# Projection stage: the V product split into two halves placed around the next block's transposes, on the tensor and scalar engines

A Trainium2 kernel in raw Bass, reviewed for correctness before it was run.

## The reference

~~~python
import numpy as np
import jax
import jax.numpy as jnp
def _softmax(x, axis=-1):
    return jax.nn.softmax(x, axis=axis)
def _gelu(x):
    return jax.nn.gelu(x, approximate=True)
def _silu(x):
    return jax.nn.silu(x)
def _sigmoid(x):
    return jax.nn.sigmoid(x)
def _layernorm(x, axis=-1, eps=1e-05):
    m = jnp.mean(x, axis=axis, keepdims=True)
    v = jnp.var(x, axis=axis, keepdims=True)
    return (x - m) / jnp.sqrt(v + eps)
def _scatter_add(tgt, idx, src, axis=0):
    return tgt.at[idx].add(src)
def _segment_sum(src, seg, n):
    return jax.ops.segment_sum(src, seg, n)
kernel_name = 'mk_seq_preln_d1_jaxref_r4_00af31'
def setup_inputs(seed: int=0):
    np.random.seed(seed)
    _w = jnp.asarray
    def _L0_attn_setup():
        import jax, jax.numpy as jnp
        import numpy as np
        EMBED_DIM = 256
        NUM_HEADS = 16
        HEAD_DIM = EMBED_DIM // NUM_HEADS
        INV_SCALE = float(HEAD_DIM) ** 0.5
        key = jax.random.key(seed)
        ks = jax.random.split(key, 9)
        E = EMBED_DIM
        s = 1.0 / np.sqrt(E)
        x = jax.random.normal(ks[0], (2, 512, E), dtype=jnp.float32)
        Wq = jax.random.uniform(ks[1], (E, E), jnp.float32, -s, s)
        bq = jax.random.uniform(ks[2], (E,), jnp.float32, -s, s)
        Wk = jax.random.uniform(ks[3], (E, E), jnp.float32, -s, s)
        bk = jax.random.uniform(ks[4], (E,), jnp.float32, -s, s)
        Wv = jax.random.uniform(ks[5], (E, E), jnp.float32, -s, s)
        bv = jax.random.uniform(ks[6], (E,), jnp.float32, -s, s)
        Wo = jax.random.uniform(ks[7], (E, E), jnp.float32, -s, s)
        bo = jax.random.uniform(ks[8], (E,), jnp.float32, -s, s)
        return {'x': x, 'Wq': Wq, 'bq': bq, 'Wk': Wk, 'bk': bk, 'Wv': Wv, 'bv': bv, 'Wo': Wo, 'bo': bo}
    _L0_attn_in = _L0_attn_setup()
    def _L0_ffn_setup():
        import jax, jax.numpy as jnp
        import numpy as np
        DIM = 256
        def _reference_tuple_inner(x, W_r, W_k, W_v, mu_r, mu_k):
            B, T, C = x.shape
            x_prev = jnp.concatenate([jnp.zeros((B, 1, C), x.dtype), x[:, :-1, :]], axis=1)
            xr = mu_r * x + (1.0 - mu_r) * x_prev
            xk = mu_k * x + (1.0 - mu_k) * x_prev
            r = jax.nn.sigmoid(jnp.einsum('btc,dc->btd', xr, W_r))
            k = jnp.einsum('btc,dc->btd', xk, W_k)
            k_act = jnp.square(jax.nn.relu(k))
            out = r * jnp.einsum('btc,dc->btd', k_act, W_v)
            new_state = x[:, -1, :]
            return (out, new_state)
        key = jax.random.key(seed)
        ks = jax.random.split(key, 6)
        B, T, C = (8, 512, DIM)
        x = jax.random.normal(ks[0], (B, T, C), dtype=jnp.float32)
        s = 1.0 / np.sqrt(C)
        W_r = jax.random.uniform(ks[1], (C, C), jnp.float32, -s, s)
        W_k = jax.random.uniform(ks[2], (C, C), jnp.float32, -s, s)
        W_v = jax.random.uniform(ks[3], (C, C), jnp.float32, -s, s)
        mu_r = jax.random.uniform(ks[4], (C,), jnp.float32)
        mu_k = jax.random.uniform(ks[5], (C,), jnp.float32)
        return {'x': x, 'W_r': W_r, 'W_k': W_k, 'W_v': W_v, 'mu_r': mu_r, 'mu_k': mu_k}
    _L0_ffn_in = _L0_ffn_setup()
    _d = {'L0_attn_x': _L0_attn_in['x'], 'L0_attn_Wq': _L0_attn_in['Wq'], 'L0_attn_bq': _L0_attn_in['bq'], 'L0_attn_Wk': _L0_attn_in['Wk'], 'L0_attn_bk': _L0_attn_in['bk'], 'L0_attn_Wv': _L0_attn_in['Wv'], 'L0_attn_bv': _L0_attn_in['bv'], 'L0_attn_Wo': _L0_attn_in['Wo'], 'L0_attn_bo': _L0_attn_in['bo'], 'L0_ffn_W_r': _L0_ffn_in['W_r'], 'L0_ffn_W_k': _L0_ffn_in['W_k'], 'L0_ffn_W_v': _L0_ffn_in['W_v'], 'L0_ffn_mu_r': _L0_ffn_in['mu_r'], 'L0_ffn_mu_k': _L0_ffn_in['mu_k']}
    _x0 = _d['L0_attn_x']
    _d['L0_attn_x'] = jax.random.normal(jax.random.fold_in(jax.random.key(seed), 1), (4, 2048, 256), dtype=_x0.dtype)
    del _x0
    return _d
def reference(L0_attn_x, L0_attn_Wq, L0_attn_bq, L0_attn_Wk, L0_attn_bk, L0_attn_Wv, L0_attn_bv, L0_attn_Wo, L0_attn_bo, L0_ffn_W_r, L0_ffn_W_k, L0_ffn_W_v, L0_ffn_mu_r, L0_ffn_mu_k):
    def _L0_attn_ref(x, Wq, bq, Wk, bk, Wv, bv, Wo, bo):
        import jax, jax.numpy as jnp
        import numpy as np
        EMBED_DIM = 256
        NUM_HEADS = 16
        HEAD_DIM = EMBED_DIM // NUM_HEADS
        INV_SCALE = float(HEAD_DIM) ** 0.5
        B, N, C = x.shape
        H, D = (NUM_HEADS, HEAD_DIM)
        q = (x @ Wq.T + bq).reshape(B, N, H, D).transpose(0, 2, 1, 3)
        k = (x @ Wk.T + bk).reshape(B, N, H, D).transpose(0, 2, 1, 3)
        v = (x @ Wv.T + bv).reshape(B, N, H, D).transpose(0, 2, 1, 3)
        logits = jnp.einsum('bhnd,bhmd->bhnm', q, k) * INV_SCALE
        attn = jax.nn.softmax(logits, axis=-1)
        h = jnp.einsum('bhnm,bhmd->bhnd', attn, v)
        concat_h = h.transpose(0, 2, 1, 3).reshape(B, N, C)
        return concat_h @ Wo.T + bo
    def _L0_ffn_ref(x, W_r, W_k, W_v, mu_r, mu_k):
        import jax, jax.numpy as jnp
        import numpy as np
        DIM = 256
        def _reference_tuple_inner(x, W_r, W_k, W_v, mu_r, mu_k):
            B, T, C = x.shape
            x_prev = jnp.concatenate([jnp.zeros((B, 1, C), x.dtype), x[:, :-1, :]], axis=1)
            xr = mu_r * x + (1.0 - mu_r) * x_prev
            xk = mu_k * x + (1.0 - mu_k) * x_prev
            r = jax.nn.sigmoid(jnp.einsum('btc,dc->btd', xr, W_r))
            k = jnp.einsum('btc,dc->btd', xk, W_k)
            k_act = jnp.square(jax.nn.relu(k))
            out = r * jnp.einsum('btc,dc->btd', k_act, W_v)
            new_state = x[:, -1, :]
            return (out, new_state)
        return _reference_tuple_inner(x, W_r, W_k, W_v, mu_r, mu_k)[0]
    x = L0_attn_x
    x = x + _L0_attn_ref(_layernorm(x, axis=-1), L0_attn_Wq, L0_attn_bq, L0_attn_Wk, L0_attn_bk, L0_attn_Wv, L0_attn_bv, L0_attn_Wo, L0_attn_bo)
    x = x + _L0_ffn_ref(_layernorm(x, axis=-1), L0_ffn_W_r, L0_ffn_W_k, L0_ffn_W_v, L0_ffn_mu_r, L0_ffn_mu_k)
    return x
_drawn_inputs = setup_inputs
def setup_inputs(seed=0):
    import zlib
    import numpy as np
    out = dict(_drawn_inputs(seed))
    spreads = {}
    factors = {'L0_attn_bk': 8.0, 'L0_attn_bv': 2.824, 'L0_ffn_W_r': 3.229, 'L0_ffn_mu_r': 6.508}
    for name, (base, spread) in spreads.items():
        noise = np.random.default_rng([zlib.crc32(name.encode()), seed]).standard_normal(out[name].shape)
        drawn = base * np.exp(spread * noise) if base else spread * noise
        out[name] = jnp.asarray(drawn.astype(out[name].dtype))
    for name, factor in factors.items():
        out[name] = (out[name] * factor).astype(out[name].dtype)
    return out
~~~

## The kernel before

This version passed the check below.

Parts that the change does not touch are left out, as marked.

~~~python
from contextlib import ExitStack
import concourse.bass as bass
from concourse import mybir
F32 = mybir.dt.float32
BF16 = mybir.dt.bfloat16
I32 = mybir.dt.int32
ALU = mybir.AluOpType
ACT = mybir.ActivationFunctionType
AX = mybir.AxisListType
P = 128
B, N, C, H = 4, 2048, 256, 16
D = C // H
KH = C // P
TB = 512
TT = TB // P
BLOCKS = B * N // TB
BPB = N // TB
G = 4
UNITS = B * H // G
QB = N // TB
ITS = UNITS * QB
CH = N // P
KB = N // TB
PARTS = 3
PAIRS = ((0, 0), (1, 0), (2, 0), (0, 1), (1, 1), (0, 2))
SR = len(PAIRS) * D
MR = SR + PARTS
QRING = 4
OUTPUTS = 2 * G
STORES = 4 + 4
SCALE = float(D) ** 0.5
EPS = 1e-5
RSQRT_SEED = float(0x5F3759DF)
DMA = 16
class Steps:
    CREDIT = 2
# ... lines 37 to 42 left out
    def done_alone(self, eng):
        eng.sem_inc(self.sem, 1)
    def value(self, block, name):
        return (block + self.CREDIT) * len(self.names) + self.names.index(name) + 1
    def wait(self, eng, block, name):
        eng.wait_ge(self.sem, self.value(block, name))
LN_STEPS = ([f"stats{t}" for t in range(TT)] + ["all stats"] + [f"meanvar{t}" for t in range(TT)] +
            ["eps", "shift", "seed"] + [f"newton{n}{s}" for n in range(3) for s in "abc"] +
# ... lines 51 to 53 left out
def layernorm(dve, steps, blk, x, xn, stats, mv, w, ready=None):
    ve, half, y, t, z = (w[:, n, :] for n in range(5))
    for n in range(TT):
        if ready:
# ... lines 58 to 65 left out
    steps.wait(dve, blk, "eps")
    steps.done(dve.tensor_scalar(half.bitcast(I32), ve.bitcast(I32), 1, None, ALU.logical_shift_right))
    steps.wait(dve, blk, "shift")
    steps.done(dve.tensor_scalar(y.bitcast(I32), half.bitcast(I32), -1.0, RSQRT_SEED, ALU.mult, ALU.add))
    last = "seed"
    for n in range(3):
# ... lines 72 to 87 left out
class AttendInputs:
    K_INC, Q_INC, V_INC = DMA * len(PAIRS), DMA * len(PAIRS), DMA
    def __init__(self, ctx, nc, q_d, k_d, v_d):
        self.q_d, self.k_d, self.v_d = q_d, k_d, v_d
        self.ks = ctx.enter_context(nc.sbuf_tensor("a_ks", [MR, 2, G, N], BF16))
        self.qs = ctx.enter_context(nc.sbuf_tensor("a_qs", [MR, QRING, G * TB], BF16))
        self.v_in = ctx.enter_context(nc.sbuf_tensor("a_vin", [P, 2, CH, G * D], F32))
        self.s_k = ctx.enter_context(nc.semaphore("a_s_k"))
        self.s_q = ctx.enter_context(nc.semaphore("a_s_q"))
        self.s_v = ctx.enter_context(nc.semaphore("a_s_v"))
        self.s_wr = [ctx.enter_context(nc.semaphore(f"p_s_wr{s}")) for s in range(2)]
# ... lines 99 to 123 left out
class MixInputs:
    HH = H // KH
    N_IN = (HH + 2) * KH
    W = H * N // P
    NW = 4 + 3 + 1
    def __init__(self, ctx, nc, x, num_d, den_d, rden_d, bv, woT, bo, wrT, wkT, wvT, mu_r, mu_k):
        def sb(name, shape):
            return ctx.enter_context(nc.sbuf_tensor(name, shape, F32))
        def sem(name):
            return ctx.enter_context(nc.semaphore(name))
        def two(name, shape):
            return [sb(f"m_{name}{s}", shape) for s in range(2)]
        self.x_v = x.rearrange("b (m t p) c -> (b m) p t c", p=P, t=TT)
        self.num_d, self.den_d, self.rden_d = num_d, den_d, rden_d
        self.weights = {"o": woT, "r": wrT, "k": wkT, "v": wvT}
        self.columns = {"bv": bv, "mr": mu_r, "mk": mu_k}
        self.bo = bo
        self.w_sb = {n: sb(f"m_w{n}", [P, KH, C]) for n in "orkv"}
        self.col = {n: sb(f"m_{n}", [P, KH]) for n in ("bv", "mr", "mk")}
        self.bo_sb = sb("m_bo", [P, C])
        self.x_sb = two("x", [P, TT, C])
        self.num, self.rden, self.hT = (two(n, [P, KH, TB]) for n in ("num", "rden", "hT"))
        self.den, self.inv = sb("m_den", [P, B, self.W]), sb("m_inv", [P, B, self.W])
        self.o_sb = sb("a_o", [P, TB])
        self.s_w, self.s_gate, self.s_inv = sem("m_s_w"), sem("m_s_gate"), sem("m_s_inv")
        self.s_den, self.s_rden = ([sem(f"m_s_{n}{seq}") for seq in range(B)] for n in ("den", "rden"))
        self.s_in = [sem(f"m_s_in{s}") for s in range(2)]
        self.s_num = sem("a_s_out")
        self.ln = Steps(sem("m_s_ln"), ["x10", "x11"] + LN_STEPS)
        self.pf = Steps(sem("m_s_pf"), ["proj0", "proj"])
        self.gf = Steps(sem("m_s_gf"), ["h0", "h1", "xb"])
        self.af = Steps(sem("m_s_af"), ["bias0", "bias1"])
    def by_seq(self, t, seq):
        return t[seq].rearrange("h (a w) -> (h a) w", w=self.W)
    def load_constants(self, sp):
        for n, src in self.weights.items():
            sp.dma_start(self.w_sb[n][:, :, :], src.rearrange("(k p) n -> p k n", p=P)).then_inc(self.s_w, DMA)
        for n, src in self.columns.items():
            sp.dma_start(self.col[n][:, :], src).then_inc(self.s_w, DMA)
        sp.dma_start(self.bo_sb[:, :], self.bo.rearrange("(o c) -> o c", o=1).to_broadcast([P, C])
                     ).then_inc(self.s_w, DMA)
    def load_sums(self, sp, seq):
        sp.dma_start(self.den[:, seq, :], self.by_seq(self.den_d, seq)).then_inc(self.s_den[seq], DMA)
    def invert(self, dve, seq):
        dve.wait_ge(self.s_den[seq], DMA)
        dve.reciprocal(self.inv[:, seq, :], self.den[:, seq, :]).then_inc(self.s_inv, 1)
    def store_inverse(self, sp, seq):
        sp.wait_ge(self.s_inv, seq + 1)
        sp.dma_start(self.by_seq(self.rden_d, seq), self.inv[:, seq, :]).then_inc(self.s_rden[seq], DMA)
    def load(self, sp, blk, n):
        s = n % 2
        self.gf.wait(sp, blk - 2, "xb")
        self.ln.wait(sp, blk - 2, "x11")
        settle(sp, self.s_gate)
        tok = bass.ds(blk * TB, TB)
        for k in range(KH):
            sp.dma_start(self.num[s][:, k, :], self.num_d[k * P:(k + 1) * P, tok]).then_inc(self.s_in[s], DMA)
            for h in range(self.HH):
                sp.dma_start(self.rden[s][h * D:(h + 1) * D, k, :],
                             self.rden_d[blk // BPB, k * self.HH + h:k * self.HH + h + 1,
                                         bass.ds((blk % BPB) * TB, TB)].to_broadcast([D, TB])
                             ).then_inc(self.s_in[s], DMA)
            sp.dma_start(self.x_sb[s][:, 2 * k:2 * k + 2, :], self.x_v[blk, :, 2 * k:2 * k + 2, :]
                         ).then_inc(self.s_in[s], DMA)
    def heads(self, pool, blk, n):
        s = n % 2
        pool.wait_ge(self.s_in[s], DMA * self.N_IN * (blk // 2 + 1))
        for k in range(KH):
            self.pf.wait(pool, blk - 2, "proj")
            self.gf.done(pool.tensor_tensor(self.hT[s][:, k, :], self.num[s][:, k, :],
                                            self.rden[s][:, k, :], ALU.mult))
        self.gf.done(pool.tensor_tensor(self.x_sb[s][:, :, :], self.x_sb[s][:, :, :],
                                        self.bo_sb[:, :].unsqueeze(1).to_broadcast([P, TT, C]), ALU.add))
    def add_bias(self, ac, blk, n):
        for k in range(KH):
            self.gf.wait(ac, blk, f"h{k}")
            self.af.done(ac.activation(self.hT[n % 2][:, k, :], self.hT[n % 2][:, k, :], ACT.Identity,
                                       bias=self.col["bv"][:, k:k + 1]))
def stage_project(nc, psum, x, wqT, wkT, wvT, bq, bk, q_d, k_d, v_d, ahead):
    with ExitStack() as ctx:
        def sb(name, shape, dt):
            return ctx.enter_context(nc.sbuf_tensor(name, shape, dt))
        def sem(name):
            return ctx.enter_context(nc.semaphore(name))
        ident = sb("p_ident", [P, P], F32)
        w_sb = {n: sb(f"p_w{n}", [P, KH, C], F32) for n in "qkv"}
        bias = {n: sb(f"p_b{n}", [P, KH], F32) for n in "qk"}
        x_sb = [sb(f"p_x{s}", [P, TT, C], F32) for s in range(2)]
        xn = [sb(f"p_xn{s}", [P, TT, C], F32) for s in range(2)]
        xnT = [sb(f"p_xnT{s}", [P, KH, TB], F32) for s in range(2)]
        full = [sb(f"p_full{s}", [P, 4, TB], F32) for s in range(2)]
        rest = [sb(f"p_rest{s}", [P, 4, TB], F32) for s in range(2)]
        parts = [sb(f"p_parts{s}", [P, 4, PARTS, TB], BF16) for s in range(2)]
        v_sb = [sb(f"p_v{s}", [P, TT, C], F32) for s in range(2)]
        stats = sb("p_stats", [P, TT, 6], F32)
        mv = sb("p_mv", [P, TT, 2], F32)
        work = sb("p_work", [P, 5, TT], F32)
        s_w = sem("p_s_w")
        s_id = sem("p_s_id")
        s_gate = sem("p_s_gate")
        s_x = [sem(f"p_s_x{s}") for s in range(2)]
        s_wr = ahead.s_wr
        jobs = [("q", 0), ("q", 1), ("k", 0), ("k", 1)]
        ln = Steps(sem("p_s_ln"), LN_STEPS)
        pe = Steps(sem("p_s_pe"), [f"{n}{h}" for n, h in jobs] + ["v0", "v1"])
        pt = Steps(sem("p_s_pt"), ["turned0", "turned1"])
        act = Steps(sem("p_s_act"), ["xnT0", "xnT1"])
        av = Steps(sem("p_s_av"), [f"{s}{n}{h}" for n, h in jobs for s in ("full_", "part0_")] + ["v0", "v1"])
        spl = Steps(sem("p_s_spl"), [f"{s}{n}{h}" for n, h in jobs for s in ("rest_", "part1_", "part2_")])
        x_v = x.rearrange("b (m t p) c -> (b m) p t c", p=P, t=TT)
        block = ctx.enter_context(nc.Block())
        @block.sync
        def _(sp):
            def load(s, blk):
                sp.dma_start(x_sb[s][:, :, :], x_v[blk, :, :, :]).then_inc(s_x[s], DMA)
            def store(s, blk):
                av.wait(sp, blk, "v1")
                settle(sp, s_gate)
                seq, tb = blk // BPB, blk % BPB
                for n in range(4):
                    sp.dma_start(v_d[seq * 4 + n, :, bass.ds(tb * TT, TT), :],
                                 v_sb[s][:, :, n * G * D:(n + 1) * G * D]).then_inc(s_wr[s], DMA)
                for j, (n, h) in enumerate(jobs):
                    spl.wait(sp, blk, f"part2_{n}{h}")
                    settle(sp, s_gate)
                    dst = (q_d[blk, h] if n == "q" else
                           k_d[seq, h, :, :, bass.ds(tb * TB, TB)])
                    sp.dma_start(dst.rearrange("a p t -> p a t"), parts[s][:, j, :, :]).then_inc(s_wr[s], DMA)
            for s in range(2):
                sp.sem_inc(s_wr[s], DMA)
                load(s, s)
            for n, src in (("q", wqT), ("k", wkT), ("v", wvT)):
                sp.dma_start(w_sb[n][:, :, :], src.rearrange("(k p) n -> p k n", p=P)).then_inc(s_w, DMA)
            for n, src in (("q", bq), ("k", bk)):
                sp.dma_start(bias[n][:, :], src).then_inc(s_w, DMA)
            with sp.Fori(0, BLOCKS // 2 - 1) as turn:
                for s in range(2):
                    blk = turn * 2 + s
                    ln.wait(sp, blk, f"norm{TT - 1}")
                    settle(sp, s_gate)
                    load(s, blk + 2)
                    store(s, blk)
            for s in range(2):
                blk = BLOCKS - 2 + s
                av.wait(sp, blk - 1, "v1")
                settle(sp, s_gate)
                ahead.first(sp, s)
                store(s, blk)
        @block.gpsimd
        def _(pool):
            make_identity(pool, ident, s_id)
        @block.vector
        def _(dve):
            ln.start(dve)
            spl.start(dve)
            def norm(blk, s, turn):
                dve.wait_ge(s_x[s], DMA * (turn + 1))
                layernorm(dve, ln, blk, x_sb[s], xn[s], stats, mv, work)
            def pair(turn, last):
                for s in range(2):
                    blk = turn * 2 + s
                    if not (last and s):
                        norm(blk + 1, 1 - s, turn + s)
                    for j, (n, h) in enumerate(jobs):
                        av.wait(dve, blk, f"part0_{n}{h}")
                        spl.done(dve.tensor_tensor(rest[s][:, j, :], full[s][:, j, :],
                                                   parts[s][:, j, 0, :], ALU.subtract))
                        spl.wait(dve, blk, f"rest_{n}{h}")
                        spl.done(dve.tensor_copy(parts[s][:, j, 1, :], rest[s][:, j, :]))
                        spl.wait(dve, blk, f"part1_{n}{h}")
                        spl.done(dve.tensor_tensor(parts[s][:, j, 2, :], rest[s][:, j, :],
                                                   parts[s][:, j, 1, :], ALU.subtract))
            norm(0, 0, 0)
            with dve.Fori(0, BLOCKS // 2 - 1) as turn:
                pair(turn, False)
            pair(BLOCKS // 2 - 1, True)
        @block.tensor
        def _(te):
            pe.start(te)
            pt.start(te)
            te.wait_ge(s_id, 2)
            def turned(blk, s):
                act.wait(te, blk - 1, "xnT1")
                for t in range(TT):
                    ln.wait(te, blk, f"norm{t}")
                    for h in range(KH):
                        m = te.transpose(psum[:, h, t * P:(t + 1) * P], xn[s][:, t, h * P:(h + 1) * P],
                                         ident[:, :])
                        if t == TT - 1:
                            pt.done(m)
            def pair(turn, last):
                for s in range(2):
                    blk = turn * 2 + s
                    act.wait(te, blk, "xnT1")
                    for j, (n, h) in enumerate(jobs):
                        av.wait(te, blk - 1, f"part0_{n}{h}")
                        for k in range(KH):
                            m = te.matmul(psum[:, 2 + j, :], w_sb[n][:, k, h * P:(h + 1) * P],
                                          xnT[s][:, k, :], start=(k == 0), stop=(k == KH - 1))
                        pe.done(m)
                    if not (last and s):
                        turned(blk + 1, 1 - s)
                    av.wait(te, blk - 1, "v1")
                    for t in range(TT):
                        o = psum[:, 6 + t // 2, (t % 2) * C:(t % 2 + 1) * C]
                        for k in range(KH):
                            m = te.matmul(o, xnT[s][:, k, t * P:(t + 1) * P], w_sb["v"][:, k, :],
                                          start=(k == 0), stop=(k == KH - 1))
                        if t % 2:
                            pe.done(m)
            turned(0, 0)
            te.wait_ge(s_w, DMA * 5)
            with te.Fori(0, BLOCKS // 2 - 1) as turn:
                pair(turn, False)
            pair(BLOCKS // 2 - 1, True)
        @block.scalar
        def _(ac):
            act.start(ac)
            av.start(ac)
            ac.wait_ge(s_w, DMA * 5)
            def keep_turned(blk, s):
                for h in range(KH):
                    pt.wait(ac, blk, f"turned{h}")
                    act.done(ac.copy(xnT[s][:, h, :], psum[:, h, :]))
            def pair(turn, last):
                for s in range(2):
                    blk = turn * 2 + s
                    ac.wait_ge(s_wr[s], DMA * (STORES * turn + 1))
                    for j, (n, h) in enumerate(jobs):
                        pe.wait(ac, blk, f"{n}{h}")
                        av.done(ac.activation(full[s][:, j, :], psum[:, 2 + j, :], ACT.Identity,
                                              bias=bias[n][:, h:h + 1]))
                        av.done(ac.activation(parts[s][:, j, 0, :], psum[:, 2 + j, :], ACT.Identity,
                                              bias=bias[n][:, h:h + 1]))
                    if not (last and s):
                        keep_turned(blk + 1, 1 - s)
                    for t in range(0, TT, 2):
                        pe.wait(ac, blk, f"v{t // 2}")
                        av.done(ac.copy(v_sb[s][:, t:t + 2, :].rearrange("p t c -> p (t c)"),
                                        psum[:, 6 + t // 2, :]))
            keep_turned(0, 0)
            with ac.Fori(0, BLOCKS // 2 - 1) as turn:
                pair(turn, False)
            pair(BLOCKS // 2 - 1, True)
def stage_attend(nc, psum, num_d, den_d, inputs, ahead):
    LEAD = CH + 5
    AHEAD = LEAD - CH
    ST, O, RING = 0, 4, 5
    NRING, TURN_AT, TURN_KB = 3, CH - AHEAD + 2, 2
    IDLE = 6 * KB + 2
    SLOTS = CH * KB + 2
    FIRST = LEAD * KB + 2
    with ExitStack() as ctx:
        def sb(name, shape, dt):
            return ctx.enter_context(nc.sbuf_tensor(name, shape, dt))
        def sem(name):
            return ctx.enter_context(nc.semaphore(name))
        ks, qs, v_in = inputs.ks, inputs.qs, inputs.v_in
        v_st = sb("a_vst", [P, CH, G, 32], F32)
        p_sb = sb("a_p", [P, 2, G, TB], F32)
        o_sb = ahead.o_sb
        ident = sb("a_ident", [P, P], BF16)
        mx = sb("a_mx", [P, G * TT, KB], F32)
        m = sb("a_m", [P, G * TT], F32)
        m_rest = sb("a_mrest", [P, G * TT], F32)
        m_parts = sb("a_mparts", [P, PARTS, G * TT], BF16)
        m_rows = sb("a_mrows", [PARTS * G * TT, P], BF16)
        s_id = sem("a_s_id")
        s_one = sem("a_s_one")
        s_k, s_q, s_v = inputs.s_k, inputs.s_q, inputs.s_v
        s_vc = sem("a_s_vc")
        s_st = sem("a_s_st")
        s_exp = sem("a_s_exp")
        s_sp = sem("a_s_sp")
        s_mx = sem("a_s_mx")
        s_ch = sem("a_s_ch")
        s_mr = sem("a_s_mr")
        s_pv = sem("a_s_pv")
        s_oe = sem("a_s_oe")
        s_out = ahead.s_num
        s_te, s_gate = sem("a_s_te"), sem("a_s_gate")
        K_INC, Q_INC, V_INC = inputs.K_INC, inputs.Q_INC, inputs.V_INC
        M_INC, OUT_INC = DMA * PARTS, DMA * OUTPUTS
        CHAIN = 5
        def stream(it, c):
            late = c >= CH - AHEAD
            return it + 1 + late, (c + AHEAD) % CH
        TURN_TILE = TURN_AT * KB + TURN_KB
        TURN = TURN_TILE + 1
        def slot(it, n):
            return FIRST + SLOTS * it + n, RING + (FIRST + n) % NRING
        def tile(it, c, kb):
            n = c * KB + kb
            return slot(it, n + (n >= IDLE) + (n >= TURN_TILE))
        def taken(c, kb):
            return 1 + (c * KB + kb == IDLE - 1)
        SKIPPED = TURN_TILE - (CH - AHEAD) * KB
        BEFORE = range(-AHEAD, CH)
        block = ctx.enter_context(nc.Block())
        @block.sync
        def _(sp):
            def rows(it):
                sp.wait_ge(s_mx, NRING + slot(it - 1, TURN)[0] + 1)
                settle(sp, s_gate)
                for a in range(PARTS):
                    sp.dma_start(qs[SR + a:SR + a + 1, it % QRING, :].rearrange("o (n p) -> o n p", p=P),
                                 m_rows[a * G * TT:(a + 1) * G * TT, :]).then_inc(s_mr, DMA)
            def out(it):
                sp.wait_ge(s_oe, it + 2)
                settle(sp, s_gate)
                seq, grp, qb = it // (G * QB), (it // QB) % G, it % QB
                for g in range(G):
                    head, row = grp * G + g, 32 * g
                    sp.dma_start(num_d[bass.ds(head * D, D), bass.ds(seq * N + qb * TB, TB)],
                                 o_sb[row:row + D, :]).then_inc(s_out, DMA)
                    sp.dma_start(den_d[seq, bass.ds(head, 1), bass.ds(qb * TB, TB)],
                                 o_sb[row + D:row + D + 1, :]).then_inc(s_out, DMA)
            def body(it, k, q):
                sp.wait_ge(s_st, it * 2 * CH + 1)
                sp.wait_ge(s_vc, it * CH + CH)
                settle(sp, s_gate)
                if k:
                    inputs.load_k(sp, it + G)
                    inputs.load_v(sp, it + G)
                else:
                    sp.sem_inc(s_k, K_INC)
                    sp.sem_inc(s_v, V_INC)
                if q:
                    inputs.load_q(sp, it + QRING - 1)
                else:
                    sp.sem_inc(s_q, Q_INC)
                if not isinstance(it, int) or it + 1 < ITS:
                    rows(it + 1)
                sp.wait_ge(s_k, K_INC * (it + G + 1))
                settle(sp, s_gate)
                sp.wait_ge(s_v, V_INC * (it + G + 1))
                settle(sp, s_gate)
                sp.wait_ge(s_q, Q_INC * (it + QRING))
                settle(sp, s_gate)
                out(it)
            sp.sem_inc(s_out, DMA)
            sp.sem_inc(s_mr, DMA)
            for n in range(2, G):
                inputs.first(sp, n)
            for s in range(2):
                sp.wait_ge(inputs.s_wr[s], DMA * (STORES * (BLOCKS // 2) + 1))
            rows(0)
            with sp.Fori(0, ITS - G) as it:
                body(it, True, True)
            for it in range(ITS - G, ITS):
                if it == ITS - 2:
                    ahead.load_constants(sp)
                    for seq in range(B - 1):
                        ahead.load_sums(sp, seq)
                if it == ITS - 1:
                    for seq in range(B - 1):
                        ahead.store_inverse(sp, seq)
                    for n in range(2):
                        sp.wait_ge(ahead.s_rden[0], DMA)
                        ahead.load(sp, n, n)
                body(it, False, it + QRING - 1 < ITS)
        @block.gpsimd
        def _(pool):
            ahead.gf.start(pool)
            make_identity(pool, ident, s_id)
            pool.wait_ge(s_id, 2)
            pool.memset(v_st[:, :, :, :], 0.0).then_inc(s_one, 1)
            pool.wait_ge(s_one, 1)
            pool.memset(v_st[:, :, :, D:D + 1], 1.0).then_inc(s_one, 1)
            for u in range(2):
                pool.wait_ge(s_one, 2 + u)
                pool.memset(ks[SR:MR, u, :, :], 1.0).then_inc(s_one, 1)
            pool.wait_ge(s_one, 4)
            def copy_v(it, c):
                pool.tensor_copy(v_st[:, c, :, 0:D],
                                 v_in[:, (it // QB) % 2, c, :].rearrange("p (g d) -> p g d", g=G)
                                 ).then_inc(s_vc, 1)
            pool.wait_ge(s_v, V_INC * G)
            for c in range(CH):
                copy_v(0, c)
            with pool.Fori(0, ITS - 1) as it:
                for c in range(CH):
                    if c in (0, CH - CH // G):
                        pool.wait_ge(s_v, V_INC * (it + G + (c > 0)))
                    pool.wait_ge(s_pv, it * CH + c + 3)
                    copy_v(it + 1, c)
            pool.wait_ge(ahead.s_w, DMA * ahead.NW)
            for n in range(2):
                ahead.heads(pool, n, n)
        @block.scalar
        def _(ac):
            ac.sem_inc(s_exp, 2)
            ac.sem_inc(s_oe, 1)
            ahead.af.start(ac)
            def exp(it, c):
                ac.wait_ge(s_pv, it * CH + c + 1)
                for half in range(2):
                    ac.wait_ge(s_st, it * 2 * CH + 2 * c + half + 1)
                    ac.activation(p_sb[:, c % 2, 2 * half:2 * half + 2, :],
                                  psum[:, ST + 2 * half:ST + 2 * half + 2, :], ACT.Exp,
                                  scale=SCALE).then_inc(s_exp, 1)
            def keep_output(it):
                ac.wait_ge(s_pv, it * CH + CH + 2)
                ac.wait_ge(s_out, it * OUT_INC + DMA)
                ac.copy(o_sb[:, :], psum[:, O, :]).then_inc(s_oe, 1)
            exp(0, 0)
            with ac.Fori(0, ITS - 1) as it:
                for c in range(1, CH):
                    exp(it, c)
                exp(it + 1, 0)
                keep_output(it)
            for c in range(1, CH):
                exp(ITS - 1, c)
            keep_output(ITS - 1)
            ac.wait_ge(ahead.s_w, DMA * ahead.NW)
            for n in range(2):
                ahead.add_bias(ac, n, n)
        @block.vector
        def _(dve):
            def chain(it, k):
# ... lines 544 to 559 left out
            def keep_rows(it):
                n, bank = slot(it, TURN)
                dve.wait_ge(s_sp, n + 1)
                dve.wait_ge(s_mr, M_INC * (it + 1) + DMA)
                dve.tensor_copy(m_rows[:, :], psum[0:PARTS * G * TT, bank, 0:P // 2].bitcast(BF16)
                                ).then_inc(s_mx, 1)
            def body(it, steps):
                for c in steps:
                    for kb in range(KB):
# ... lines 569 to 573 left out
                        dve.wait_ge(s_sp, n + 1)
                        dve.tensor_reduce(mx[:, stream(it, c)[1], kb:kb + 1], psum[:, bank, :], AX.X, ALU.max
                                          ).then_inc(s_mx, taken(c, kb))
                        if c == CH - AHEAD:
# ... lines 578 to 593 left out
        def _(te):
            def scores(it, c, half):
                te.wait_ge(s_exp, it * 2 * CH + 2 * c + half + 1)
                for g in range(2 * half, 2 * half + 2):
                    mm = te.matmul(psum[:, ST + g, :], ks[0:MR, (it // QB) % 2, g, c * P:(c + 1) * P],
                                   qs[0:MR, it % QRING, g * TB:(g + 1) * TB], start=True, stop=True)
                mm.then_inc(s_st, 1)
            def peak(it, c, kbs):
                blk, pair = stream(it, c)
                for kb in kbs:
# ... lines 604 to 606 left out
                    te.wait_ge(s_mx, n + 1)
                    te.matmul(psum[:, bank, :], qs[0:SR, blk % QRING, pair * P:(pair + 1) * P],
                              ks[0:SR, (blk // QB) % 2, pair // TT, kb * TB:(kb + 1) * TB],
                              start=True, stop=True).then_inc(s_sp, taken(c, kb))
            def turn(it):
# ... lines 612 to 614 left out
                settle(te, s_te)
                te.transpose(psum[0:PARTS * G * TT, bank, 0:P // 2].bitcast(BF16),
                             m_parts[:, :, :].rearrange("p a n -> p (a n)"), ident[:, :]).then_inc(s_sp, 1)
            def times_v(it, c):
# ... lines 619 to 622 left out
                for g in range(G):
                    mm = te.matmul(psum[32 * g:32 * g + 32, O, :], v_st[:, c, g, :],
                                   p_sb[:, c % 2, g, :], start=(c == 0), stop=(c == CH - 1))
                mm.then_inc(s_pv, 1)
# ... lines 627 to 674 left out
def stage_mix(nc, psum, inputs, out):
    with ExitStack() as ctx:
        def sb(name, shape, dt):
            return ctx.enter_context(nc.sbuf_tensor(name, shape, dt))
        def sem(name):
            return ctx.enter_context(nc.semaphore(name))
        def two(name, shape):
            return [sb(f"m_{name}{s}", shape, F32) for s in range(2)]
        ident = sb("m_ident", [P, P], F32)
        w_sb, col, x_sb, hT = inputs.w_sb, inputs.col, inputs.x_sb, inputs.hT
        x1 = [sb(f"m_x1{n}", [P, TT, C], F32) for n in range(BPB)]
        xn = sb("m_xn", [P, TT, C], F32)
# ... lines 687 to 754 left out
        def _(ac):
            for steps in (at, ab):
                steps.start(ac)
            def keep_turned(blk, n):
                for k in range(KH):
                    pf_t.wait(ac, blk, f"turned{k}")
                    vb.wait(ac, blk - 1, "prev")
                    at.done(ac.copy(xT[n % 2][:, k, 1:TB + 1], psum[:, 2 + k, :]))
            def turn(blk, n):
                s = n % 2
                pb_.wait(ac, blk, "k")
                gb.wait(ac, blk - 1, "sq")
                ab.done(ac.activation(kr[:, :, :], psum[:, 4:6, :], ACT.Relu))
                pb_.wait(ac, blk, "r")
                vy.wait(ac, blk - 2, "gated")
                ab.done(ac.activation(gate[s][:, :, :].rearrange("p t c -> p (t c)"),
                                      psum[:, 6:8, :].rearrange("p a c -> p (a c)"), ACT.Sigmoid))
                if there(blk + 1):
                    keep_turned(blk + 1, n + 1)
# ... lines 774 to 778 left out
        def _(dve):
            for steps in (vb, vy):
                steps.start(dve)
            def front(blk, n):
# ... lines 783 to 787 left out
                for b in range(2):
                    pf.wait(dve, blk, ("proj0", "proj")[b])
                    ln.done(dve.tensor_tensor(x1[n % BPB][:, 2 * b:2 * b + 2, :].rearrange("p t c -> p (t c)"),
                                              psum[:, b, :],
                                              x_sb[s][:, 2 * b:2 * b + 2, :].rearrange("p t c -> p (t c)"),
                                              ALU.add))
# ... lines 794 to 809 left out
            def back(blk, n):
# ... lines 811 to 814 left out
                vy.done(dve.tensor_tensor(y[s][:, :, :].rearrange("p t c -> p (t c)"),
                                          psum[:, 4:6, :].rearrange("p a c -> p (a c)"),
                                          gate[s][:, :, :].rearrange("p t c -> p (t c)"), ALU.mult))
            def turn(blk, n):
# ... lines 819 to 825 left out
        def _(te):
# ... lines 827 to 829 left out
            def by_token(bank, lhsT, w, steps, halves=False):
                for t in range(TT):
                    for k in range(KH):
                        mm = te.matmul(psum[:, bank + t // 2, (t % 2) * C:(t % 2 + 1) * C],
                                       lhsT[:, k, t * P:(t + 1) * P], w[:, k, :],
                                       start=(k == 0), stop=(k == KH - 1))
# ... lines 836 to 838 left out
            def proj(blk, n):
                af.wait(te, blk, "bias1")
                ln.wait(te, blk - 1, "x11")
                by_token(0, hT[n % 2], w_sb["o"], pf, halves=True)
            def turned(blk, n):
                at.wait(te, blk - 1, "xT1")
                for t in range(TT):
                    ln.wait(te, blk, f"norm{t}")
                    for h in range(KH):
                        mm = te.transpose(psum[:, 2 + h, t * P:(t + 1) * P], xn[:, t, h * P:(h + 1) * P],
                                          ident[:, :])
                        if t == TT - 1:
                            pf_t.done(mm)
            def products(blk, n):
# ... lines 853 to 855 left out
                for h in range(KH):
                    for k in range(KH):
                        mm = te.matmul(psum[:, 4 + h, :], w_sb["k"][:, k, h * P:(h + 1) * P], xk[s][:, k, :],
                                       start=(k == 0), stop=(k == KH - 1))
                pb_.done(mm)
                vb.wait(te, blk, "xr1")
                ab.wait(te, blk - 1, "gate")
                by_token(6, xr[s], w_sb["r"], pb_)
            def value(blk, n):
                gb.wait(te, blk, "sq")
                by_token(4, ka, w_sb["v"], pb_)
            def turn(blk, n):
                if there(blk + 1):
                    proj(blk + 1, n + 1)
                products(blk, n)
                if there(blk + 1):
                    turned(blk + 1, n + 1)
                value(blk, n)
            proj(0, 0)
            turned(0, 0)
            turns(te, turn)
def build(nc, a):
# ... lines 878 to 884 left out
    with ExitStack() as ctx:
        psum = ctx.enter_context(nc.psum_tensor("psum", [P, 8, TB], F32))
        attend_inputs = AttendInputs(ctx, nc, q_d, k_d, v_d)
        mix_inputs = MixInputs(ctx, nc, a["x"], num_d, den_d, rden_d, a["bv"], a["woT"], a["bo"], a["fwrT"],
                               a["fwkT"], a["fwvT"], a["mu_r"], a["mu_k"])
        stage_project(nc, psum, a["x"], a["wqT"], a["wkT"], a["wvT"], a["bq"], a["bk"], q_d, k_d, v_d,
                      attend_inputs)
        stage_attend(nc, psum, num_d, den_d, attend_inputs, mix_inputs)
        stage_mix(nc, psum, mix_inputs, a["out"])
def kernel(L0_attn_x, L0_attn_Wq, L0_attn_bq, L0_attn_Wk, L0_attn_bk, L0_attn_Wv, L0_attn_bv,
           L0_attn_Wo, L0_attn_bo, L0_ffn_W_r, L0_ffn_W_k, L0_ffn_W_v, L0_ffn_mu_r, L0_ffn_mu_k):
# ... lines 896 to 905 left out
    a = {n: nc.dram_tensor(n, w.shape, mybir.dt.from_np(w.dtype), kind="ExternalInput").ap()
         for n, w in arrays.items()}
    a["out"] = nc.dram_tensor("out", (B, N, C), F32, kind="ExternalOutput").ap()
# ... lines 909 to 911 left out
~~~

## The change

The change gives the tensor engine work that does not depend on the next block's layer norm before it turns to that block's transposes. The V product of a block is cut into two halves of two token tiles, one per PSUM bank. The first half runs right after the Q and K products, the second after the transposes of the next block. The scalar engine evacuates in the same order: first half of V, transposed activations, second half of V. Each half waits only for its own bank to be emptied.

~~~diff
--- before.py
+++ after.py
@@ -310,8 +310,16 @@
                         m = te.transpose(psum[:, h, t * P:(t + 1) * P], xn[s][:, t, h * P:(h + 1) * P],
                                          ident[:, :])
                         if t == TT - 1:
                             pt.done(m)
+            def value(blk, s, half):
+                av.wait(te, blk - 1, f"v{half}")
+                for t in range(2 * half, 2 * half + 2):
+                    o = psum[:, 6 + half, (t % 2) * C:(t % 2 + 1) * C]
+                    for k in range(KH):
+                        m = te.matmul(o, xnT[s][:, k, t * P:(t + 1) * P], w_sb["v"][:, k, :],
+                                      start=(k == 0), stop=(k == KH - 1))
+                pe.done(m)
             def pair(turn, last):
                 for s in range(2):
                     blk = turn * 2 + s
                     act.wait(te, blk, "xnT1")
@@ -320,18 +328,12 @@
                         for k in range(KH):
                             m = te.matmul(psum[:, 2 + j, :], w_sb[n][:, k, h * P:(h + 1) * P],
                                           xnT[s][:, k, :], start=(k == 0), stop=(k == KH - 1))
                         pe.done(m)
+                    value(blk, s, 0)
                     if not (last and s):
                         turned(blk + 1, 1 - s)
-                    av.wait(te, blk - 1, "v1")
-                    for t in range(TT):
-                        o = psum[:, 6 + t // 2, (t % 2) * C:(t % 2 + 1) * C]
-                        for k in range(KH):
-                            m = te.matmul(o, xnT[s][:, k, t * P:(t + 1) * P], w_sb["v"][:, k, :],
-                                          start=(k == 0), stop=(k == KH - 1))
-                        if t % 2:
-                            pe.done(m)
+                    value(blk, s, 1)
             turned(0, 0)
             te.wait_ge(s_w, DMA * 5)
             with te.Fori(0, BLOCKS // 2 - 1) as turn:
                 pair(turn, False)
@@ -344,8 +346,12 @@
             def keep_turned(blk, s):
                 for h in range(KH):
                     pt.wait(ac, blk, f"turned{h}")
                     act.done(ac.copy(xnT[s][:, h, :], psum[:, h, :]))
+            def keep_v(blk, s, half):
+                pe.wait(ac, blk, f"v{half}")
+                av.done(ac.copy(v_sb[s][:, 2 * half:2 * half + 2, :].rearrange("p t c -> p (t c)"),
+                                psum[:, 6 + half, :]))
             def pair(turn, last):
                 for s in range(2):
                     blk = turn * 2 + s
                     ac.wait_ge(s_wr[s], DMA * (STORES * turn + 1))
@@ -354,14 +360,12 @@
                         av.done(ac.activation(full[s][:, j, :], psum[:, 2 + j, :], ACT.Identity,
                                               bias=bias[n][:, h:h + 1]))
                         av.done(ac.activation(parts[s][:, j, 0, :], psum[:, 2 + j, :], ACT.Identity,
                                               bias=bias[n][:, h:h + 1]))
+                    keep_v(blk, s, 0)
                     if not (last and s):
                         keep_turned(blk + 1, 1 - s)
-                    for t in range(0, TT, 2):
-                        pe.wait(ac, blk, f"v{t // 2}")
-                        av.done(ac.copy(v_sb[s][:, t:t + 2, :].rearrange("p t c -> p (t c)"),
-                                        psum[:, 6 + t // 2, :]))
+                    keep_v(blk, s, 1)
             keep_turned(0, 0)
             with ac.Fori(0, BLOCKS // 2 - 1) as turn:
                 pair(turn, False)
             pair(BLOCKS // 2 - 1, True)
~~~

## The check

The check is the build for the chip, then a run in the instruction-level simulator with its race detector on. The run must end, and the outputs must be finite and agree with the reference within bounds. The ways it can end:

A. it passes
B. a data race: two accesses to the same memory (SBUF, PSUM or DRAM) that nothing orders, a PSUM bank conflict among them
C. a semaphore race: a wait that different increments can meet, or an increment or clear that is not ordered with a wait and can change what the wait sees
D. deadlock or hang: instructions wait on each other for ever, whether the build finds the cycle, the simulator stops, or the run times out
E. NaN or inf turns up in an output or on the way
F. wrong values: finite, but they differ from the reference by more than the check allows
G. a read of memory that was never written or still holds another tile's data, or an access out of bounds
H. the build refuses the kernel: no space, an operand or instruction that the hardware rules do not allow, or a check of the builder such as low-precision accumulation
I. the chip stops the program with an error

## The review, before the run

**Increment order of the shared counters.** `Steps` gives one number per block and name, so increments must come in list order.
- `pe` lists q0, q1, k0, k1, v0, v1. The tensor engine still signals four jobs, then `value(blk, s, 0)`, then `value(blk, s, 1)`, each with one `pe.done(m)` after its loop. That is six per block, with v0 of block 0 at 2·6+5 = 17 and v1 at 18.
- `av` lists eight bias steps, then v0 and v1. The scalar engine does eight activations, `keep_v(…, 0)`, `keep_v(…, 1)`, which is ten per block.
- `keep_turned` now falls between the two V copies, but it signals `act`, and the transposes signal `pt`. Neither disturbs `pe` or `av`.
- The last block skips `turned` and `keep_turned` on both engines and still runs both halves.

**First trip.** `av.wait(te, blk - 1, f"v{half}")` with blk = 0 asks for (−1+2)·10+9 = 19 and then 20. The body of `start` is left out. The old code already waited for 20 at this point, so the credit covers both.

**PSUM banks 6 and 7.** The old code held both banks behind v1 of the previous block. Now half 0 writes only bank 6 and waits for v0, the copy that reads `psum[:, 6 + half, :]` with half 0. Half 1 writes only bank 7 behind v1. While the scalar engine reads one of these banks, the tensor engine writes the other or banks 0 and 1. The Trainium skill's page "PSUM — Partial Sum Buffer" makes the bank and quadrant the unit of conflict, so different banks are safe. The two column groups in one bank run one after the other, each with its own start and stop, as before.

**PSUM banks 0 and 1.** `turned` still opens with `act.wait(te, blk - 1, "xnT1")`, called with blk + 1. The previous copies out of these banks have therefore finished.

**xnT, the place that deserves the least trust.** `value(blk, s, 1)` reads `xnT[s]` while the scalar engine may already run `keep_turned(blk + 1, 1 - s)`. That writes the other buffer. The next write of `xnT[s]` is `keep_turned(blk + 2, s)`. Before it, the scalar engine has passed `pe.wait(ac, blk, "v1")` in `keep_v(blk, s, 1)`, so all reads are over. For the first half, `act.wait(te, blk, "xnT1")` at the top of the block orders the fill before the read.

**v_sb and its stores.** The copy of half 0 comes earlier, but still after `ac.wait_ge(s_wr[s], DMA * (STORES * turn + 1))`. That wait covers all eight stores of block blk − 2. The store waits for `av` v1, which remains the last increment of the block, so both halves have landed.

**Other users of the counters.** The vector engine waits only on the `part0_` steps, ahead of both V steps. The rewrite of `xn` stays ordered through q0 of the block, which follows that block's transposes in tensor program order. The prefetch before `ahead.first` waits for v1 of blk − 1, and its meaning is unchanged.

**Deadlock.** The new dependence is that the scalar engine needs pe v0 before `keep_turned(blk + 1)`.
- Pe v0 needs the Q and K products and av v0 of blk − 1. The scalar engine produces the latter before `keep_turned(blk)`, whose xnT1 the tensor engine has already awaited.
- `turned(blk + 1)` needs the norm of blk + 1. The vector engine does that before the splits of blk, from an x load issued before the store of blk − 1.
- `value(…, 1)` needs v1 of blk − 1, copied before the scalar engine began blk. No cycle closes.

**Shapes and numerics.** For half h the tiles are 2h and 2h+1 in bank 6+h, equal to the old `6 + t // 2`. Each copy is [128, 512] on both sides. Operands, dtypes and accumulation order are identical. `value` and `keep_v` hide no name used in their scopes. No instruction gains a longer run of waits than elsewhere in this stage.

A 94%, B 2%, C 1%, D 1%, E 0%, F 1%, G 0%, H 1%, I 0%

Forecast: A

## The result

The version passed the check.

## Which parts matter

Each of these was run through the same check:

- the change without its part at lines 324 to 333 (from `if not (last and s):`) of the kernel before: passed the check

## Why

The full change passed, and so did the change without its part at lines 324 to 333. That part is read here as the tensor engine's new order in `pair`, so the second run keeps the old tensor order beside the new scalar order. What follows on single places is reading; no run isolates any of them.

**Counter numbers.** Each block still gives `pe` six signals and `av` ten, in list order. For block 0 the V steps of `pe` are 17 and 18, and those of `av` are 29 and 30. Over 16 blocks `pe` ends at 108 and `av` at 180. `keep_turned` now sits between the two V copies but signals `act`, so it does not shift them. Had `pe.done(m)` stood inside the loop over `t`, v0 would have been met after one tile. The scalar engine could then have copied bank 6 while its second half was still to be written (not run).

**Bank 7.** This is the thinnest place. In the scalar engine's code, `keep_turned(blk + 1, 1 - s)` stands before `keep_v(blk, s, 1)`. So when the tensor engine passes `act.wait(te, blk, "xnT1")`, the bank 7 copy of block blk − 1 may still be ahead. No other wait on the tensor engine's path reaches that copy. The `part0_` waits precede it, and `norm` of blk + 1 hangs on an x load issued before the store of blk − 1. Only `av.wait(te, blk - 1, f"v{half}")` with half 1 orders the two. Waiting for v0 in both halves would leave the scalar read and the tensor write of bank 7 unordered (not run).

**Bank 6.** Here the order is doubled. The scalar engine copies bank 6 of blk − 1 before `keep_turned(blk)`, whose xnT1 the tensor engine awaits at the top of the block. The wait for v0 states the same order directly.

**xnT.** The second V half reads `xnT[s]` while the scalar engine may be writing `xnT[1 - s]`. The next write of `xnT[s]` is in `keep_turned(blk + 2, s)`. Before it, in scalar program order, stands `keep_v(blk, s, 1)` with `pe.wait(ac, blk, f"v{half}")`.

**v_sb.** Both copies stay behind `ac.wait_ge(s_wr[s], DMA * (STORES * turn + 1))`. The store waits for v1, still the last `av` step of the block.

**Progress.** In the run with the part left out, tensor code order is `turned(blk + 1)` and then all V products. Scalar code order is `keep_v(blk, s, 0)` and then `keep_turned(blk + 1)`. The scalar engine waits for a v0 that comes after the transposes. The transposes need `act` of blk, already signalled, and the norm of blk + 1, which comes before the splits of blk on the vector engine, so nothing closes. That run shows that the two engines need not change order together in this direction. In the full change both sides follow one order. Waiting on `av` of blk instead of blk − 1 would have closed a cycle: the tensor wait stands before `pe.done`, and the copy that would meet it stands behind `pe.wait` (not run).

The evidence does not settle whether the new tensor order works beside the old scalar order (not run). It gives no timing, so whether the new order is faster is open. The bodies of `start` and `done` are left out above, so their part is inferred from `value` and from the pass.

## On a chip

Nothing shown ran on a chip. The Trainium skill's page "PSUM — Partial Sum Buffer" reports that two engines on one bank and quadrant at once raise an error there, while different banks run clean. By the code, this change rests on the per-bank waits around banks 6 and 7, whose real overlap and timing a simulator pass does not measure.

## The review in hindsight

The forecast of A was right. Two steps decided it: counting `pe` at six and `av` at ten per block with the V steps in list order, and treating banks 6 and 7 separately, with "half 0 writes only bank 6 and waits for v0" and "Half 1 writes only bank 7 behind v1". The deadlock paragraph also held. It traced what pe v0 needs before `keep_turned(blk + 1)` and found av v0 of blk − 1 already signalled by then.

One weighting could be better. The review named `xnT` as the place deserving the least trust, but there the wait for v1 sits in scalar program order ahead of the next write. Bank 7 hangs on a single wait: the scalar engine signals xnT1 of blk before it copies v1 of blk − 1, so no other wait on the tensor engine covers that read. The review gave it one correct sentence without saying that nothing backs it up. The review's list of what the tensor engine writes meanwhile also leaves out banks 2 to 5: the Q and K products of blk can run while bank 7 of blk − 1 is still being read. Those are different banks. Neither point affected the forecast.

## What to carry to other kernels

When one wait over several PSUM banks is split into a wait per bank, check each bank alone: which engine reads it last, and whether any other wait would cover that read if the new one were wrong. The Trainium skill's page "PSUM — Partial Sum Buffer" gives bank and quadrant as the unit to guard. When work moves across another step on two engines, recount every shared counter in list order, then also try the mixed order of old on one engine and new on the other; here one such mix passed.
